# A change to a kernel

A Trainium2 kernel in raw Bass. Each change is traced through the code before it is run; then its result is given, and at the end why.

## The inputs

From the reference program:

~~~python
kernel_name = 'mk_flamingo_gated_d2_seqx_r8_72f58e'
~~~

The reference program's inputs, by name, type and shape:

~~~text
x: float32 [8, 128, 512]
ctx_4096: float32 [8, 128, 512]
mask_SxS2_bk0: bool [128, 128]
g_xattn: float32 [2]
g_ffn: float32 [2]
L0_ffn_lora_A: float32 [8, 16, 512]
L0_ffn_lora_B: float32 [8, 512, 16]
L0_ffn_W: float32 [512, 512]
L0_ffn_bias: float32 [512]
L0_ffn_lora_weights: float32 [8]
L1_xattn_w_q: float32 [512, 512]
L1_xattn_w_k: float32 [128, 512]
L1_xattn_w_v: float32 [128, 512]
L1_xattn_w_out: float32 [512, 512]
L1_ffn_A: float32 [64, 16, 512]
L1_ffn_B: float32 [64, 512, 16]
L1_ffn_Wr: float32 [64, 512]
~~~

## The kernel

This version passes the check below. Parts that the changes do not touch are left out, as marked.

~~~python
from contextlib import ExitStack
import numpy as np
import concourse.bass as bass
from concourse import mybir
F32 = mybir.dt.float32
BF16 = mybir.dt.bfloat16
F32R = mybir.dt.float32r
ALU = mybir.AluOpType
ACT = mybir.ActivationFunctionType
AX = mybir.AxisListType.X
B, S, D = 8, 128, 512
P = 128
C = D // P
PAIRS = B // 2
EPS = 1e-5
DELAYS = 9
TAKEN = -2.0 ** 127
STAND_IN = -1.5 * 2.0 ** 127
FILL = 7
HEADS, GROUPS, DH = 32, 8, 16
HPG = HEADS // GROUPS
PAIRS_G = GROUPS // 2
VW = DH + 1
SLOTS = (0, 1, 0), (0, 0, 1)
TOP_ROW = 3 * 32
STACK = TOP_ROW + 4
EXPERTS, TOPK, RANK = 64, 16, 16
KR = EXPERTS * RANK
KC = KR // P
MATS = ["FA", "FB2", "FC1", "FC2", "FO", "G1", "G2", "H1", "H2", "J1", "J2", "ID"]
# ... lines 31 to 33 left out
    re = r <= S // 2
# ... lines 35 to 59 left out
MATS = list(transform_matrices())
def flamingo_kernel(nc, x, ctx_in, mask, mask_t, gates, w_base, lora_a, lora_b, lora_w, bias, wq, wk, wv, wo,
                    moe_a, moe_b, w_router, mats, parity, out):
    with ExitStack() as st:
        def sb(name, shape, dt=F32):
            return st.enter_context(nc.sbuf_tensor(name, shape, dt))
        def sem(name):
            return st.enter_context(nc.semaphore(name))
        def sems(name):
            return [sem(f"{name}{u}") for u in (0, 1)]
        X = sb("X", [P, B, D])
# ... lines 71 to 76 left out
        par = sb("par", [P, 4])
        g_in = sb("g_in", [P, 4])
        tg = sb("tg", [P, 4])
        WQ = sb("WQ", [P, 2, C, D], F32R)
        WK = sb("WK", [P, 2, C, P], F32R)
        WV = sb("WV", [P, 2, C, P], F32R)
        WO = sb("WO", [P, 2, C, D], F32R)
# ... lines 84 to 86 left out
        ctx_s = sb("ctx_s", [P, 2, D])
        xn = sb("xn", [P, 2, D])
# ... lines 89 to 91 left out
        xT = sb("xT", [P, 2, 2, C, P], F32R)
        early = ExitStack()
        def sb1(name, shape, dt=F32):
            return early.enter_context(nc.sbuf_tensor(name, shape, dt))
        M = sb1("M", [P, len(MATS), S])
# ... lines 97 to 99 left out
        LA = sb1("LA", [P, D])
        LB = sb1("LB", [P, D])
        lw = sb1("lw", [P, 2])
        BI = sb1("BI", [P, D])
# ... lines 104 to 120 left out
        MA = sb("MA", [P, 2, C, KR], F32R)
        MB = sb("MB", [P, 2, KC, D], F32R)
        WR = sb("WR", [P, 2, C, EXPERTS], F32R)
        cT = sb("cT", [P, 2, 2, C, P], F32R)
        qp = sb("qp", [P, 2, 2, D], F32R)
        kp = sb("kp", [P, 2, 2, 2, S], F32R)
        kf = xn[:, :, 0:2 * S].rearrange("p u (e s) -> p u e s", e=2)
        qst = sb("qst", [P, 2, PAIRS_G, D], F32R)
        kst = sb("kst", [P, 2, PAIRS_G, 2, S], F32R)
        vx = sb("vx", [P, 2, GROUPS, VW])
        att, aT = xn, xT
        ET = sb("ET", [P, 4, HPG, S])
        mx = sb("mx", [P, 2, 2, PAIRS_G, HPG])
        mT = sb("mT", [HEADS, 2, 2, S], F32R)
# ... lines 135 to 137 left out
        rl = sb("rl", [P, 2, 2, EXPERTS])
        rt = sb("rt", [P, 2, 2, 8])
        re = sb("re", [P, 2, EXPERTS])
        rk = sb("rk", [P, 2, EXPERTS])
        G = sb("G", [P, 2, EXPERTS])
        rs = sb("rs", [P, 2, 4])
        bank = st.enter_context(nc.psum_tensor("bank", [P, 8, D], F32))
        x_in, ctx_ld = [sem(f"x_in{b}") for b in range(B)], sems("ctx_ld")
# ... lines 146 to 154 left out
        normed = [sem(f"normed{p}") for p in range(4)]
        x_new = [sems(f"x_new{p}_") for p in range(4)]
        b1_mm, b2_mm, a_mm, c1_mm = (sem(n) for n in ("b1_mm", "b2_mm", "a_mm", "c1_mm"))
        c2_mm, cT_mm = sems("c2_mm"), sems("cT_mm")
# ... lines 159 to 166 left out
        xT_mm = [sem(f"xT_mm{p}") for p in range(4)]
        xT_high = [sem(f"xT_high{p}") for p in range(4)]
        xT_low = [sem(f"xT_low{p}") for p in range(4)]
        y_mm = sem("y_mm")
        cT_high, cT_low, q_mm, q_high, q_low, kv_mm, k_set, k_high, k_low, v_set = (
            sem(n) for n in ("cT_high", "cT_low", "q_mm", "q_high", "q_low", "kv_mm", "k_set", "k_high", "k_low", "v_set"))
        ones_set = sem("ones_set")
        stacked, maxima_in = sems("stacked"), sems("maxima_in")
        score_mm, row_max, mT_mm, mT_high, mT_low = (sem(n) for n in ("score_mm", "row_max", "mT_mm", "mT_high", "mT_low"))
        less_mm, probs, av_mm = (sem(n) for n in ("less_mm", "probs", "av_mm"))
        inv_den, att_set, aT_mm, aT_high, aT_low, o_mm = (
            sem(n) for n in ("inv_den", "att_set", "aT_mm", "aT_high", "aT_low", "o_mm"))
# ... lines 179 to 185 left out
        N_ATTN = len(staged)
# ... lines 187 to 189 left out
        def raw_view(like):
            return raw[:, 0:like.shape[1] * like.shape[2]].rearrange("p (c n) -> p c n", c=like.shape[1])
        X_BANK, C_BANK, Q_BANK, K_BANK = (0, 4), (1, 7), (2, 0), (3, 1)
        SCORE_RING, LESS_RING, AV_BANK, SPARE = (4, 7, 2), (3, 0), (5, 6), 1
        block = st.enter_context(nc.Block())
        @block.sync
        def _(sp):
            for u in (0, 1):
                sp.sem_inc(cT_mm[u], 1)
                for p in range(4):
                    sp.sem_inc(x_new[p][u], 1)
            sp.dma_start(M[:], mats).then_inc(mats_in, 16)
            for u in (0, 1):
                sp.dma_start(ctx_s[:, u, :], ctx_in[u]).then_inc(ctx_ld[u], 16)
            for b in range(B):
                sp.dma_start(X[:, b, :], x[b]).then_inc(x_in[b], 16)
            sp.dma_start(raw_view(staged[0][0]), staged[0][0]).then_inc(raw_in, 16)
            with sp.Fori(0, PAIRS - 1) as i:
                for u in (0, 1):
                    sp.wait_ge(c2_mm[u], i + 1)
                    sp.dma_start(ctx_s[:, u, :], ctx_in[2 * i + u + 2]).then_inc(ctx_ld[u], 16)
            for n in range(1, N_ATTN):
                sp.wait_ge(raw_split, n)
                sp.dma_start(raw_view(staged[n][0]), staged[n][0]).then_inc(raw_in, 16)
            for n in range(N_ATTN, len(staged)):
                sp.wait_ge(raw_split, n)
                sp.dma_start(raw_view(staged[n][0]), staged[n][0]).then_inc(raw_in, 16)
            for u in (0, 1):
                sp.wait_ge(c2_mm[u], PAIRS)
            with sp.Fori(0, PAIRS) as i:
                for u in (0, 1):
                    sp.wait_ge(cT_mm[u], i + 1)
                    sp.dma_start(ctx_s[:, u, :], ctx_in[2 * i + u]).then_inc(ctx_ld[u], 16)
                for u in (0, 1):
                    b = 2 * i + u
                    sp.wait_ge(q_low, b + 1)
                    for slot, part in enumerate(SLOTS[0]):
                        for r in range(PAIRS_G):
                            sp.dma_start(qst[32 * slot:32 * slot + 32, u, r, :].bitcast(F32),
                                         qp[32 * r:32 * r + 32, u, part, :].bitcast(F32)).then_inc(stacked[u], 16)
                    sp.wait_ge(k_low, b + 1)
                    for slot, part in enumerate(SLOTS[1]):
                        for r in range(PAIRS_G):
                            sp.dma_start(kst[32 * slot:32 * slot + 32, u, r, :, :].bitcast(F32),
                                         kp[32 * r:32 * r + 32, u, part, :, :].bitcast(F32)).then_inc(stacked[u], 16)
                for u in (0, 1):
                    sp.wait_ge(mT_low, 2 * i + u + 1)
                    for e in (0, 1):
                        for part in (0, 1):
                            row = TOP_ROW + 2 * e + part
                            sp.dma_start(qst[row:row + 1, u, :, :].rearrange("p r (j n) -> p (r j) n", j=HPG).bitcast(F32),
                                         mT[16 * e:16 * e + 16, u, part, :].bitcast(F32)).then_inc(maxima_in[u], 16)
            with sp.Fori(0, PAIRS) as i:
                for u in (0, 1):
                    sp.wait_ge(x_new[3][u], i + 2)
                    sp.dma_start(out[2 * i + u], X[:, 2 * i + u, :]).then_inc(stored, 16)
            sp.wait_ge(stored, 16 * B)
# ... lines 247 to 255 left out
            def inverse_std(p, b, u):
                pool.wait_ge(stats_done[p], b + 1)
                pool.wait_ge(consts_set, 5)
                g.tensor_tensor(rstd[:, bass.ds(b, 1)], stats[:, b, 1:2], neg_half[:], ALU.pow).then_inc(rstd_done[p], 1)
# ... lines 260 to 303 left out
        def _(act):
# ... lines 305 to 317 left out
            def copy(dst, src):
                return a.activation(dst, src, ACT.Copy)
# ... lines 320 to 346 left out
            with act.Fori(0, PAIRS) as i:
                for u in (0, 1):
                    act.wait_ge(xT_mm[1], 2 * i + u + 1)
                    copy(xT[:, u, 0, :, :], bank[:, 4 * u, :]).then_inc(xT_high[1], 1)
            with act.Fori(0, PAIRS) as i:
                for u in (0, 1):
                    b = 2 * i + u
                    act.wait_ge(xT_mm[2], b + 1)
                    copy(xT[:, u, 0, :, :], bank[:, X_BANK[u], :]).then_inc(xT_high[2], 1)
                    act.wait_ge(cT_mm[u], i + 2)
                    copy(cT[:, u, 0, :, :], bank[:, C_BANK[u], :]).then_inc(cT_high, 1)
                for u in (0, 1):
                    b = 2 * i + u
                    act.wait_ge(q_mm, b + 1)
                    copy(qp[:, u, 0, :], bank[:, Q_BANK[u], :]).then_inc(q_high, 1)
                    act.wait_ge(k_set, 2 * b + 2)
                    copy(kp[:, u, 0, :, :], kf[:, u, :, :]).then_inc(k_high, 1)
                for u in (0, 1):
                    act.wait_ge(mT_mm, 2 * i + u + 1)
                    a.activation(mT[:, u, 0, :], bank[0:HEADS, SPARE, 0:S], ACT.Copy, scale=-1.0).then_inc(mT_high, 1)
                for u in (0, 1):
                    b = 2 * i + u
                    for n in range(GROUPS):
                        if n >= 4:
                            act.wait_ge(av_mm, GROUPS * b + n - 3)
                        act.wait_ge(less_mm, GROUPS * b + n + 1)
                        a.activation(ET[:, n % 4, :, :], bank[:, LESS_RING[n % 2], :], ACT.Exp,
                                     scale=DH ** -0.5).then_inc(probs, 1)
                        if u == 1 and n == 3:
                            act.wait_ge(aT_mm, b)
                            copy(aT[:, 0, 0, :, :], bank[:, SPARE, :]).then_inc(aT_high, 1)
                act.wait_ge(aT_mm, 2 * i + 2)
                copy(aT[:, 1, 0, :, :], bank[:, SPARE, :]).then_inc(aT_high, 1)
            with act.Fori(0, PAIRS) as i:
                for u in (0, 1):
# ... lines 382 to 394 left out
        def _(dve):
            v = nc.vector
            def settle():
                v.memset(tick[:], 0.0)
            def token_stats(p, b, u):
                settle()
                v.bn_stats(bn[:, u, :], X[:, b, :]).then_inc(bn_done[p], 1)
                dve.wait_ge(bn_done[p], b + 1)
                settle()
                v.bn_aggr(mv[:, u, :], bn[:, u, :]).then_inc(mv_done[p], 1)
                dve.wait_ge(mv_done[p], b + 1)
                v.tensor_tensor(stats[:, b, :], mv[:, u, :], zero_eps[:], ALU.add).then_inc(stats_done[p], 1)
            def low(dst, whole, high):
                return v.tensor_tensor(dst, whole, high.bitcast(F32), ALU.subtract)
            def normalise(p, b, u):
                dve.wait_ge(rstd_done[p], b + 1)
                v.tensor_scalar(xn[:, u, :], X[:, b, :], stats[:, b, 0:1], rstd[:, bass.ds(b, 1)],
                                ALU.subtract, ALU.mult).then_inc(normed[p], 1)
# ... lines 413 to 424 left out
            def correlation_products(b, u):
                k = 4 * u
                dve.wait_ge(a_mm, b + 1)
                dve.wait_ge(b1_out, b + 1)
                v.tensor_tensor(spec[u][0], bank[:, k + 2, :], B1s[u], ALU.mult).then_inc(corr_prod, 1)
                dve.wait_ge(b2_out, b + 1)
                v.tensor_tensor(spec[u][1], bank[:, k + 2, :], B2s[u], ALU.mult).then_inc(corr_prod, 1)
# ... lines 432 to 515 left out
            def attended(b, u, half):
                m = bank[:, AV_BANK[half], 0:4 * HPG * VW].rearrange("p (h w) -> p h w", w=VW)
                dve.wait_ge(av_mm, GROUPS * b + 4 * half + 4)
                v.reciprocal(iden[:, half, :], m[:, :, DH]).then_inc(inv_den, 1)
                dve.wait_ge(inv_den, 2 * b + half + 1)
                o = att[:, u, half * 256:(half + 1) * 256].rearrange("p (h w) -> p h w", w=DH)
                v.tensor_tensor(o, m[:, :, 0:DH], iden[:, half, :].unsqueeze(2).broadcast_to([P, 4 * HPG, DH]),
                                ALU.mult).then_inc(att_set, 1)
            def add_attention(i, u):
                b = 2 * i + u
                dve.wait_ge(aT_high, b + 1)
                low(aT[:, u, 1, :, :], bank[:, SPARE, :], aT[:, u, 0, :, :]).then_inc(aT_low, 1)
                dve.wait_ge(o_mm, b + 1)
                v.tensor_tensor(X[:, b, :], bank[:, SPARE, :], X[:, b, :], ALU.add).then_inc(x_new[2][u], 1)
                dve.wait_ge(x_new[2][u], i + 2)
                token_stats(3, b, u)
            with dve.Fori(0, PAIRS) as i:
                for u in (0, 1):
                    normalise(2, 2 * i + u, u)
                for u in (0, 1):
                    b = 2 * i + u
                    dve.wait_ge(xT_high[2], b + 1)
                    low(xT[:, u, 1, :, :], bank[:, X_BANK[u], :], xT[:, u, 0, :, :]).then_inc(xT_low[2], 1)
                    dve.wait_ge(cT_high, b + 1)
                    low(cT[:, u, 1, :, :], bank[:, C_BANK[u], :], cT[:, u, 0, :, :]).then_inc(cT_low, 1)
                for u in (0, 1):
                    b = 2 * i + u
                    dve.wait_ge(q_high, b + 1)
                    low(qp[:, u, 1, :], bank[:, Q_BANK[u], :], qp[:, u, 0, :]).then_inc(q_low, 1)
                    dve.wait_ge(kv_mm, b + 1)
                    for e in (0, 1):
                        v.tensor_scalar(kf[:, u, e, :], bank[:, K_BANK[u], 0:S], par[:, e:e + 1], None, ALU.mult).then_inc(k_set, 1)
                    v.tensor_copy(vx[:, u, :, 0:DH], bank[:, K_BANK[u], S:2 * S].rearrange("p (g w) -> p g w", w=DH)).then_inc(v_set, 1)
                    dve.wait_ge(k_high, b + 1)
                    low(kp[:, u, 1, :, :], kf[:, u, :, :], kp[:, u, 0, :, :]).then_inc(k_low, 1)
                for u in (0, 1):
                    b = 2 * i + u
                    for n in range(8):
                        half, r = n // 4, n % 4
                        dve.wait_ge(score_mm, 8 * b + n + 1)
                        v.reduce_max(mx[:, u, :, r, 2 * half:2 * half + 2].rearrange("p e j -> p j e"),
                                     bank[:, SCORE_RING[n % 3], :].rearrange("p (j e s) -> p j e s", j=2, e=2), AX).then_inc(row_max, 1)
                    dve.wait_ge(mT_high, b + 1)
                    v.scalar_tensor_tensor(mT[:, u, 1, :], bank[0:HEADS, SPARE, 0:S], -1.0, mT[:, u, 0, :].bitcast(F32),
                                           ALU.mult, ALU.subtract).then_inc(mT_low, 1)
                attended(2 * i, 0, 0)
                attended(2 * i, 0, 1)
                add_attention(i, 0)
                attended(2 * i + 1, 1, 0)
                attended(2 * i + 1, 1, 1)
                add_attention(i, 1)
            def choose_experts(b, u):
                s = bank[:, 4 * u + 1, 0:EXPERTS]
                dve.wait_ge(r_mm, b + 1)
                settle()
                v.max(rt[:, u, 0, :], s).then_inc(r_top, 1)
                dve.wait_ge(r_top, b + 1)
                v.tensor_scalar(rs[:, u, 0:1], rt[:, u, 0, 0:1], -1.0, None, ALU.mult).then_inc(r_neg, 1)
                v.match_replace(rl[:, u, 0, :], rt[:, u, 0, :], s, TAKEN).then_inc(r_less, 1)
                dve.wait_ge(r_less, b + 1)
                settle()
                v.max(rt[:, u, 1, :], rl[:, u, 0, :]).then_inc(r_top2, 1)
                dve.wait_ge(r_top2, b + 1)
                settle()
                v.match_replace(rl[:, u, 1, :], rt[:, u, 1, :], rl[:, u, 0, :], TAKEN).then_inc(r_less2, 1)
                dve.wait_ge(r_less2, b + 1)
                dve.wait_ge(r_exp, b + 1)
                v.scalar_tensor_tensor(rk[:, u, :], rl[:, u, 1, :], TAKEN, re[:, u, :],
                                       ALU.is_equal, ALU.mult).then_inc(r_kept, 1)
                dve.wait_ge(r_kept, b + 1)
                v.reduce_sum(rs[:, u, 1:2], rk[:, u, :], AX).then_inc(r_sum, 1)
                dve.wait_ge(r_sum, b + 1)
                v.reciprocal(rs[:, u, 2:3], rs[:, u, 1:2]).then_inc(r_inv, 1)
                dve.wait_ge(r_inv, b + 1)
                v.tensor_scalar(G[:, u, :], rk[:, u, :], rs[:, u, 2:3], None, ALU.mult).then_inc(gate_set, 1)
                dve.wait_ge(gate_set, b + 1)
                for q in (0, 1):
                    dve.wait_ge(h_mm, 2 * b + q + 1)
                    v.tensor_tensor(hg[u][:, 32 * q:32 * q + 32, :],
                                    bank[:, 4 * u + 2 + q, :].rearrange("p (k r) -> p k r", r=RANK),
                                    G[:, u, 32 * q:32 * q + 32].unsqueeze(2).broadcast_to([P, 32, RANK]),
                                    ALU.mult).then_inc(hg_set, 1)
# ... lines 598 to 614 left out
        def _(pe):
            t = nc.tensor
            def mm(o, l, r, start=True, stop=True):
                return t.matmul(o, l, r, start=start, stop=stop)
            def mm3(o, l, r, start=True, stop=True):
                mm(o, l[0], r[0], start, False)
                mm(o, l[0], r[1], False, False)
                return mm(o, l[1], r[0], False, stop)
            def transposes(o, src):
                for c in range(C):
                    last = t.transpose(o[:, c * P:(c + 1) * P], src[:, c * P:(c + 1) * P], ident)
                return last
# ... lines 627 to 689 left out
            def transposed_inputs(i, u):
                b = 2 * i + u
                pe.wait_ge(normed[2], b + 1)
                transposes(bank[:, X_BANK[u], :], xn[:, u, :]).then_inc(xT_mm[2], 1)
                pe.wait_ge(ctx_ld[u], 16 * i + 16 * PAIRS + 16)
                transposes(bank[:, C_BANK[u], :], ctx_s[:, u, :]).then_inc(cT_mm[u], 1)
            def projections(i, u):
                b = 2 * i + u
                x_parts = [[xT[:, u, w, c, :] for w in (0, 1)] for c in range(C)]
                c_parts = [[cT[:, u, w, c, :] for w in (0, 1)] for c in range(C)]
                pe.wait_ge(xT_low[2], b + 1)
                for j in range(HPG):
                    js = slice(j * P, (j + 1) * P)
                    for c in range(C):
                        last = mm3(bank[:, Q_BANK[u], js], [WQ[:, w, c, js] for w in (0, 1)], x_parts[c], c == 0, c == C - 1)
                last.then_inc(q_mm, 1)
                pe.wait_ge(cT_low, b + 1)
                for c in range(C):
                    mm3(bank[:, K_BANK[u], 0:P], [WK[:, w, c, :] for w in (0, 1)], c_parts[c], c == 0, c == C - 1)
                for c in range(C):
                    last = mm3(bank[:, K_BANK[u], P:2 * P], c_parts[c], [WV[:, w, c, :] for w in (0, 1)], c == 0, c == C - 1)
                last.then_inc(kv_mm, 1)
            def scores_for_max(i, u):
                b = 2 * i + u
                pe.wait_ge(stacked[u], 16 * 24 * i + 16 * 24)
                for n in range(8):
                    half, r = n // 4, n % 4
                    o = bank[:, SCORE_RING[n % 3], :]
                    if n >= 3:
                        pe.wait_ge(row_max, 8 * b + n - 2)
                    elif u == 1:
                        pe.wait_ge(row_max, 8 * b)
                    elif n == 0:
                        pe.wait_ge(xT_low[2], b + 2)
                    elif n == 1:
                        pe.wait_ge(cT_low, b + 2)
                    else:
                        pe.wait_ge(q_low, b + 1)
                    mm(o, ident_bf[:], never[:, 0, :].unsqueeze(1).broadcast_to([P, 4, S]), stop=False)
                    for jl in (0, 1):
                        j = 2 * half + jl
                        last = mm(o[:, jl * 256:(jl + 1) * 256], qst[0:TOP_ROW, u, r, j * P:(j + 1) * P],
                                  kst[0:TOP_ROW, u, r, :, :], False, jl == 1)
                    last.then_inc(score_mm, 1)
            def turned_maxima(i, u):
                b = 2 * i + u
                if u == 0:
                    pe.wait_ge(k_low, b + 2)
                    pe.wait_ge(v_set, b + 2)
                else:
                    pe.wait_ge(mT_low, b)
                pe.wait_ge(row_max, 8 * b + 8)
                t.transpose(bank[0:HEADS, SPARE, 0:S], mx[:, u, :, :, :].rearrange("p e r j -> p (e r j)"), ident).then_inc(mT_mm, 1)
            def scores_less_max(i, u, g):
                b = 2 * i + u
                o = bank[:, LESS_RING[g % 2], :]
                if g == 0:
                    pe.wait_ge(maxima_in[u], 64 * i + 64)
                if g >= 2:
                    pe.wait_ge(probs, GROUPS * b + g - 1)
                elif u == 1:
                    pe.wait_ge(probs, GROUPS * b)
                elif g == 0:
                    pe.wait_ge(v_set, b + 1)
                    pe.wait_ge(k_low, b + 1)
                else:
                    pe.wait_ge(q_low, b + 2)
                mm(o, ident_bf[:], never[:, 1, :].unsqueeze(1).broadcast_to([P, HPG, S]), stop=False)
                mm(o, kst[attn_rows, u, g // 2, g % 2, :], qst[attn_rows, u, g // 2, :], False, True).then_inc(less_mm, 1)
            def attend(i, u, g):
                b = 2 * i + u
                if g % 4 == 0:
                    if u == 1:
                        pe.wait_ge(att_set, 2 * b - 1 + g // 4)
                pe.wait_ge(probs, GROUPS * b + g + 1)
                for j in range(HPG):
                    at = (g % 4 * HPG + j) * VW
                    last = mm(bank[:, AV_BANK[g // 4], at:at + VW], ET[:, g % 4, j, :], vx[:, u, g, :])
                last.then_inc(av_mm, 1)
            def turned_attention(i, u):
                b = 2 * i + u
                pe.wait_ge(att_set, 2 * b + 2)
                if u == 0:
                    pe.wait_ge(mT_low, b + 2)
                else:
                    pe.wait_ge(x_new[2][0], i + 2)
                transposes(bank[:, SPARE, :], att[:, u, :]).then_inc(aT_mm, 1)
            def output_projection(i, u):
                b = 2 * i + u
                pe.wait_ge(aT_low, b + 1)
                for c in range(C):
                    last = mm3(bank[:, SPARE, :], [aT[:, u, w, c, :] for w in (0, 1)], [WO[:, w, c, :] for w in (0, 1)],
                               c == 0, c == C - 1)
                last.then_inc(o_mm, 1)
            with pe.Fori(0, PAIRS) as i:
                pe.wait_ge(x_new[2][1], i + 1)
                for u in (0, 1):
                    transposed_inputs(i, u)
                for u in (0, 1):
                    projections(i, u)
# ... lines 790 to 792 left out
                for u in (0, 1):
                    for g in range(GROUPS + 1):
                        if g < GROUPS:
                            scores_less_max(i, u, g)
                        if g > 0:
                            attend(i, u, g - 1)
                        if u == 1 and g == 2:
                            turned_attention(i, 0)
                        if u == 1 and g == 5:
                            output_projection(i, 0)
                turned_attention(i, 1)
                output_projection(i, 1)
            pe.wait_ge(raw_split, len(staged))
# ... lines 806 to 837 left out
def kernel(x, ctx_4096, mask_SxS2_bk0, g_xattn, g_ffn, L0_ffn_lora_A, L0_ffn_lora_B, L0_ffn_W, L0_ffn_bias,
# ... lines 839 to 842 left out
    def rows_by_chunk(w):
        return w.reshape(-1, P, w.shape[-1]).transpose(1, 0, 2)
# ... lines 845 to 867 left out
    for name, a in arrays.items():
        a = np.ascontiguousarray(a)
        ins[f"in_{name}"] = a
        args.append(nc.dram_tensor(f"in_{name}", a.shape, mybir.dt.from_np(a.dtype), kind="ExternalInput").ap())
    out = nc.dram_tensor("out", (B, S, D), F32, kind="ExternalOutput").ap()
# ... lines 873 to 876 left out
~~~

## The check

Each version is built for the chip and then run in the instruction-level simulator with its race detector on. The run must end, and the outputs must be finite and agree with the reference within bounds. A version can fail by a data race, a semaphore race, a deadlock, NaN or inf, wrong values, a read of memory that it has not written, or a refusal by the build. The simulator fills memory that was never written with NaN and refuses most reads of bytes that still belong to an earlier tile.

## Change 1, to the kernel above

~~~diff
--- before.py
+++ after.py
@@ -121,13 +121,14 @@
         MA = sb("MA", [P, 2, C, KR], F32R)
         MB = sb("MB", [P, 2, KC, D], F32R)
         WR = sb("WR", [P, 2, C, EXPERTS], F32R)
-        cT = sb("cT", [P, 2, 2, C, P], F32R)
-        qp = sb("qp", [P, 2, 2, D], F32R)
+        cT = sb("cT", [P, C, 2, 2, P], F32R)
+        qp = sb("qp", [P, 2, 2, HPG, S], F32R)
         kp = sb("kp", [P, 2, 2, 2, S], F32R)
-        kf = xn[:, :, 0:2 * S].rearrange("p u (e s) -> p u e s", e=2)
+        kf = sb("kf", [P, 2, 2, S])
         qst = sb("qst", [P, 2, PAIRS_G, D], F32R)
         kst = sb("kst", [P, 2, PAIRS_G, 2, S], F32R)
         vx = sb("vx", [P, 2, GROUPS, VW])
+        xT3 = xT.rearrange("p u w c n -> p (u w c n)").rearrange("p (c w u n) -> p c w u n", c=C, w=2, u=2)
         att, aT = xn, xT
         ET = sb("ET", [P, 4, HPG, S])
         mx = sb("mx", [P, 2, 2, PAIRS_G, HPG])
@@ -135,12 +136,12 @@
         iden = sb("iden", [P, 2, 4 * HPG])
         hg = [ET[:, 2 * u:2 * u + 2, :, :].rearrange("p a h (k r) -> p (a h k) r", r=RANK) for u in (0, 1)]
         hT = [qst[:, u, :, :].rearrange("p a (c n) -> p a c n", n=P).rearrange("p (w a) c n -> p w (a c) n", w=2) for u in (0, 1)]
-        rl = sb("rl", [P, 2, 2, EXPERTS])
-        rt = sb("rt", [P, 2, 2, 8])
-        re = sb("re", [P, 2, EXPERTS])
-        rk = sb("rk", [P, 2, EXPERTS])
-        G = sb("G", [P, 2, EXPERTS])
-        rs = sb("rs", [P, 2, 4])
+        rl = ctx_s[:, :, 0:2 * EXPERTS].rearrange("p u (k e) -> p u k e", k=2)
+        re, rk, G = (ctx_s[:, :, k * EXPERTS:(k + 1) * EXPERTS] for k in (2, 3, 4))
+        rt = ctx_s[:, :, 5 * EXPERTS:5 * EXPERTS + 16].rearrange("p u (k e) -> p u k e", k=2)
+        rs = ctx_s[:, :, 5 * EXPERTS + 16:5 * EXPERTS + 20]
+        q_turn = nc.dram_tensor("q_turn", (P, 2, 2, HPG * S), F32, kind="Internal").ap()
+        k_turn = nc.dram_tensor("k_turn", (P, 2, 2, 2 * S), F32, kind="Internal").ap()
         bank = st.enter_context(nc.psum_tensor("bank", [P, 8, D], F32))
         x_in, ctx_ld = [sem(f"x_in{b}") for b in range(B)], sems("ctx_ld")
         mats_in, gate_in, mask_in = sem("mats_in"), sem("gate_in"), sem("mask_in")
@@ -168,10 +169,11 @@
         xT_high = [sem(f"xT_high{p}") for p in range(4)]
         xT_low = [sem(f"xT_low{p}") for p in range(4)]
         y_mm = sem("y_mm")
-        cT_high, cT_low, q_mm, q_high, q_low, kv_mm, k_set, k_high, k_low, v_set = (
-            sem(n) for n in ("cT_high", "cT_low", "q_mm", "q_high", "q_low", "kv_mm", "k_set", "k_high", "k_low", "v_set"))
+        cT_high, cT_low, q_mm, q_high, q_low, k_mm, v_mm, k_set, k_high, k_low, v_set = (
+            sem(n) for n in ("cT_high", "cT_low", "q_mm", "q_high", "q_low", "k_mm", "v_mm", "k_set", "k_high", "k_low", "v_set"))
         ones_set = sem("ones_set")
         stacked, maxima_in = sems("stacked"), sems("maxima_in")
+        q_away, k_away = sem("q_away"), sem("k_away")
         score_mm, row_max, mT_mm, mT_high, mT_low = (sem(n) for n in ("score_mm", "row_max", "mT_mm", "mT_high", "mT_low"))
         less_mm, probs, av_mm = (sem(n) for n in ("less_mm", "probs", "av_mm"))
         inv_den, att_set, aT_mm, aT_high, aT_low, o_mm = (
@@ -189,13 +191,14 @@
         staged += [(moe_b[:, c0:c0 + 4, :], MB[:, :, c0:c0 + 4, :], 3, 2.0) for c0 in (0, 4)]
         def raw_view(like):
             return raw[:, 0:like.shape[1] * like.shape[2]].rearrange("p (c n) -> p c n", c=like.shape[1])
-        X_BANK, C_BANK, Q_BANK, K_BANK = (0, 4), (1, 7), (2, 0), (3, 1)
-        SCORE_RING, LESS_RING, AV_BANK, SPARE = (4, 7, 2), (3, 0), (5, 6), 1
+        RING, LESS_RING, AV_BANK, SPARE = (0, 1, 2), (3, 4), (5, 6), 7
+        STEPS = 2 * GROUPS
+        AHEAD = {0: ("x", 0), 1: ("x", 1), 2: ("c", 0), 4: ("c", 1), 6: ("q", 0), 9: ("q", 1), 11: ("k", 0), 13: ("v", 1)}
+        AHEAD_BANK = {("x", 0): 0, ("x", 1): 1, ("c", 0): 2, ("c", 1): 0, ("q", 0): 1, ("q", 1): 2, ("k", 0): 0, ("v", 1): 2}
         block = st.enter_context(nc.Block())
         @block.sync
         def _(sp):
             for u in (0, 1):
-                sp.sem_inc(cT_mm[u], 1)
                 for p in range(4):
                     sp.sem_inc(x_new[p][u], 1)
             sp.dma_start(M[:], mats).then_inc(mats_in, 16)
@@ -216,22 +219,25 @@
                 sp.dma_start(raw_view(staged[n][0]), staged[n][0]).then_inc(raw_in, 16)
             for u in (0, 1):
                 sp.wait_ge(c2_mm[u], PAIRS)
-            with sp.Fori(0, PAIRS) as i:
-                for u in (0, 1):
-                    sp.wait_ge(cT_mm[u], i + 1)
-                    sp.dma_start(ctx_s[:, u, :], ctx_in[2 * i + u]).then_inc(ctx_ld[u], 16)
-                for u in (0, 1):
-                    b = 2 * i + u
-                    sp.wait_ge(q_low, b + 1)
+                sp.dma_start(ctx_s[:, u, :], ctx_in[u]).then_inc(ctx_ld[u], 16)
+            def stack(pair, after_group):
+                sp.wait_ge(q_low, 2 * pair + 2)
+                sp.dma_start(q_turn, qp[:].rearrange("p w u j n -> p w u (j n)").bitcast(F32)).then_inc(q_away, 16)
+                sp.wait_ge(k_low, pair + 1)
+                sp.dma_start(k_turn, kp[:].rearrange("p w u e n -> p w u (e n)").bitcast(F32)).then_inc(k_away, 16)
+                sp.wait_ge(q_away, 16 * pair + 16)
+                for u in (0, 1):
+                    if after_group:
+                        after_group(u)
                     for slot, part in enumerate(SLOTS[0]):
-                        for r in range(PAIRS_G):
-                            sp.dma_start(qst[32 * slot:32 * slot + 32, u, r, :].bitcast(F32),
-                                         qp[32 * r:32 * r + 32, u, part, :].bitcast(F32)).then_inc(stacked[u], 16)
-                    sp.wait_ge(k_low, b + 1)
+                        sp.dma_start(qst[32 * slot:32 * slot + 32, u, :, :].bitcast(F32),
+                                     q_turn.rearrange("(r p) w u n -> w u p r n", p=32)[part, u]).then_inc(stacked[u], 16)
+                    if u == 0:
+                        sp.wait_ge(k_away, 16 * pair + 16)
                     for slot, part in enumerate(SLOTS[1]):
-                        for r in range(PAIRS_G):
-                            sp.dma_start(kst[32 * slot:32 * slot + 32, u, r, :, :].bitcast(F32),
-                                         kp[32 * r:32 * r + 32, u, part, :, :].bitcast(F32)).then_inc(stacked[u], 16)
+                        sp.dma_start(kst[32 * slot:32 * slot + 32, u, :, :, :].rearrange("p r e n -> p r (e n)").bitcast(F32),
+                                     k_turn.rearrange("(r p) w u n -> w u p r n", p=32)[part, u]).then_inc(stacked[u], 16)
+            def maxima(i):
                 for u in (0, 1):
                     sp.wait_ge(mT_low, 2 * i + u + 1)
                     for e in (0, 1):
@@ -239,6 +245,14 @@
                             row = TOP_ROW + 2 * e + part
                             sp.dma_start(qst[row:row + 1, u, :, :].rearrange("p r (j n) -> p (r j) n", j=HPG).bitcast(F32),
                                          mT[16 * e:16 * e + 16, u, part, :].bitcast(F32)).then_inc(maxima_in[u], 16)
+            stack(0, None)
+            with sp.Fori(0, PAIRS - 1) as i:
+                for u in (0, 1):
+                    sp.wait_ge(cT_mm[u], i + 1)
+                    sp.dma_start(ctx_s[:, u, :], ctx_in[2 * i + u + 2]).then_inc(ctx_ld[u], 16)
+                maxima(i)
+                stack(i + 1, lambda u: sp.wait_ge(less_mm, STEPS * i + GROUPS * (u + 1)))
+            maxima(PAIRS - 1)
             with sp.Fori(0, PAIRS) as i:
                 for u in (0, 1):
                     sp.wait_ge(x_new[3][u], i + 2)
@@ -348,35 +362,46 @@
                 for u in (0, 1):
                     act.wait_ge(xT_mm[1], 2 * i + u + 1)
                     copy(xT[:, u, 0, :, :], bank[:, 4 * u, :]).then_inc(xT_high[1], 1)
-            with act.Fori(0, PAIRS) as i:
-                for u in (0, 1):
-                    b = 2 * i + u
-                    act.wait_ge(xT_mm[2], b + 1)
-                    copy(xT[:, u, 0, :, :], bank[:, X_BANK[u], :]).then_inc(xT_high[2], 1)
-                    act.wait_ge(cT_mm[u], i + 2)
-                    copy(cT[:, u, 0, :, :], bank[:, C_BANK[u], :]).then_inc(cT_high, 1)
-                for u in (0, 1):
-                    b = 2 * i + u
-                    act.wait_ge(q_mm, b + 1)
-                    copy(qp[:, u, 0, :], bank[:, Q_BANK[u], :]).then_inc(q_high, 1)
-                    act.wait_ge(k_set, 2 * b + 2)
-                    copy(kp[:, u, 0, :, :], kf[:, u, :, :]).then_inc(k_high, 1)
+            def ahead_high(pair, item, n):
+                o = bank[:, AHEAD_BANK[item, n], :]
+                if item == "x":
+                    act.wait_ge(xT_mm[2], 2 * pair + n + 1)
+                    copy(xT3[:, :, 0, n, :], o.rearrange("p (c n) -> p c n", c=C)).then_inc(xT_high[2], 1)
+                elif item == "c":
+                    act.wait_ge(cT_mm[n], pair + 1)
+                    copy(cT[:, :, 0, n, :], o.rearrange("p (c n) -> p c n", c=C)).then_inc(cT_high, 1)
+                elif item == "q":
+                    act.wait_ge(q_mm, 2 * pair + n + 1)
+                    for u in (0, 1):
+                        copy(qp[:, 0, u, 2 * n:2 * n + 2, :],
+                             o.rearrange("p (j u n) -> p j u n", j=2, u=2)[:, :, u, :]).then_inc(q_high, 1)
+                elif item == "k":
+                    act.wait_ge(k_set, 2 * pair + 2)
+                    copy(kp[:, 0, :, :, :], kf[:]).then_inc(k_high, 1)
+            def minus_maxima(i):
                 for u in (0, 1):
                     act.wait_ge(mT_mm, 2 * i + u + 1)
                     a.activation(mT[:, u, 0, :], bank[0:HEADS, SPARE, 0:S], ACT.Copy, scale=-1.0).then_inc(mT_high, 1)
-                for u in (0, 1):
-                    b = 2 * i + u
-                    for n in range(GROUPS):
-                        if n >= 4:
-                            act.wait_ge(av_mm, GROUPS * b + n - 3)
-                        act.wait_ge(less_mm, GROUPS * b + n + 1)
-                        a.activation(ET[:, n % 4, :, :], bank[:, LESS_RING[n % 2], :], ACT.Exp,
-                                     scale=DH ** -0.5).then_inc(probs, 1)
-                        if u == 1 and n == 3:
-                            act.wait_ge(aT_mm, b)
-                            copy(aT[:, 0, 0, :, :], bank[:, SPARE, :]).then_inc(aT_high, 1)
+            def attention(i, ahead):
+                minus_maxima(i)
+                for s in range(STEPS):
+                    if s >= 4:
+                        act.wait_ge(av_mm, STEPS * i + s - 3)
+                    act.wait_ge(less_mm, STEPS * i + s + 1)
+                    a.activation(ET[:, s % 4, :, :], bank[:, LESS_RING[s % 2], :], ACT.Exp,
+                                 scale=DH ** -0.5).then_inc(probs, 1)
+                    if ahead and s in AHEAD:
+                        ahead_high(i + 1, *AHEAD[s])
+                    if s == 12:
+                        act.wait_ge(aT_mm, 2 * i + 1)
+                        copy(aT[:, 0, 0, :, :], bank[:, SPARE, :]).then_inc(aT_high, 1)
                 act.wait_ge(aT_mm, 2 * i + 2)
                 copy(aT[:, 1, 0, :, :], bank[:, SPARE, :]).then_inc(aT_high, 1)
+            for item in AHEAD.values():
+                ahead_high(0, *item)
+            with act.Fori(0, PAIRS - 1) as i:
+                attention(i, True)
+            attention(PAIRS - 1, False)
             with act.Fori(0, PAIRS) as i:
                 for u in (0, 1):
                     b = 2 * i + u
@@ -521,49 +546,82 @@
                 o = att[:, u, half * 256:(half + 1) * 256].rearrange("p (h w) -> p h w", w=DH)
                 v.tensor_tensor(o, m[:, :, 0:DH], iden[:, half, :].unsqueeze(2).broadcast_to([P, 4 * HPG, DH]),
                                 ALU.mult).then_inc(att_set, 1)
+            def attention_low(i, u):
+                dve.wait_ge(aT_high, 2 * i + u + 1)
+                low(aT[:, u, 1, :, :], bank[:, SPARE, :], aT[:, u, 0, :, :]).then_inc(aT_low, 1)
             def add_attention(i, u):
                 b = 2 * i + u
-                dve.wait_ge(aT_high, b + 1)
-                low(aT[:, u, 1, :, :], bank[:, SPARE, :], aT[:, u, 0, :, :]).then_inc(aT_low, 1)
                 dve.wait_ge(o_mm, b + 1)
                 v.tensor_tensor(X[:, b, :], bank[:, SPARE, :], X[:, b, :], ALU.add).then_inc(x_new[2][u], 1)
                 dve.wait_ge(x_new[2][u], i + 2)
                 token_stats(3, b, u)
-            with dve.Fori(0, PAIRS) as i:
-                for u in (0, 1):
-                    normalise(2, 2 * i + u, u)
-                for u in (0, 1):
-                    b = 2 * i + u
-                    dve.wait_ge(xT_high[2], b + 1)
-                    low(xT[:, u, 1, :, :], bank[:, X_BANK[u], :], xT[:, u, 0, :, :]).then_inc(xT_low[2], 1)
-                    dve.wait_ge(cT_high, b + 1)
-                    low(cT[:, u, 1, :, :], bank[:, C_BANK[u], :], cT[:, u, 0, :, :]).then_inc(cT_low, 1)
-                for u in (0, 1):
-                    b = 2 * i + u
-                    dve.wait_ge(q_high, b + 1)
-                    low(qp[:, u, 1, :], bank[:, Q_BANK[u], :], qp[:, u, 0, :]).then_inc(q_low, 1)
-                    dve.wait_ge(kv_mm, b + 1)
+            def ahead_low(pair, item, n):
+                o = bank[:, AHEAD_BANK[item, n], :]
+                if item == "x":
+                    dve.wait_ge(xT_high[2], 2 * pair + n + 1)
+                    low(xT3[:, :, 1, n, :], o.rearrange("p (c n) -> p c n", c=C), xT3[:, :, 0, n, :]).then_inc(xT_low[2], 1)
+                elif item == "c":
+                    dve.wait_ge(cT_high, 2 * pair + n + 1)
+                    low(cT[:, :, 1, n, :], o.rearrange("p (c n) -> p c n", c=C), cT[:, :, 0, n, :]).then_inc(cT_low, 1)
+                elif item == "q":
+                    dve.wait_ge(q_high, 4 * pair + 2 * n + 2)
+                    js = slice(2 * n, 2 * n + 2)
+                    for u in (0, 1):
+                        last = low(qp[:, 1, u, js, :], o.rearrange("p (j u n) -> p j u n", j=2, u=2)[:, :, u, :],
+                                   qp[:, 0, u, js, :])
+                    last.then_inc(q_low, 1)
+                elif item == "k":
+                    dve.wait_ge(k_mm, pair + 1)
                     for e in (0, 1):
-                        v.tensor_scalar(kf[:, u, e, :], bank[:, K_BANK[u], 0:S], par[:, e:e + 1], None, ALU.mult).then_inc(k_set, 1)
-                    v.tensor_copy(vx[:, u, :, 0:DH], bank[:, K_BANK[u], S:2 * S].rearrange("p (g w) -> p g w", w=DH)).then_inc(v_set, 1)
-                    dve.wait_ge(k_high, b + 1)
-                    low(kp[:, u, 1, :, :], kf[:, u, :, :], kp[:, u, 0, :, :]).then_inc(k_low, 1)
-                for u in (0, 1):
-                    b = 2 * i + u
-                    for n in range(8):
-                        half, r = n // 4, n % 4
-                        dve.wait_ge(score_mm, 8 * b + n + 1)
-                        v.reduce_max(mx[:, u, :, r, 2 * half:2 * half + 2].rearrange("p e j -> p j e"),
-                                     bank[:, SCORE_RING[n % 3], :].rearrange("p (j e s) -> p j e s", j=2, e=2), AX).then_inc(row_max, 1)
-                    dve.wait_ge(mT_high, b + 1)
-                    v.scalar_tensor_tensor(mT[:, u, 1, :], bank[0:HEADS, SPARE, 0:S], -1.0, mT[:, u, 0, :].bitcast(F32),
-                                           ALU.mult, ALU.subtract).then_inc(mT_low, 1)
-                attended(2 * i, 0, 0)
-                attended(2 * i, 0, 1)
-                add_attention(i, 0)
-                attended(2 * i + 1, 1, 0)
+                        v.tensor_scalar(kf[:, :, e, :], o[:, 0:2 * S].rearrange("p (u n) -> p u n", u=2), par[:, e:e + 1], None,
+                                        ALU.mult).then_inc(k_set, 1)
+                    values(pair, 0)
+                    dve.wait_ge(k_high, pair + 1)
+                    low(kp[:, 1, :, :, :], kf[:], kp[:, 0, :, :, :]).then_inc(k_low, 1)
+            def values(pair, u):
+                dve.wait_ge(v_mm, 2 * pair + u + 1)
+                v.tensor_copy(vx[:, u, :, 0:DH], bank[:, AHEAD_BANK["kv"[u], u], (2 + u) * S:(3 + u) * S]
+                              .rearrange("p (g w) -> p g w", w=DH)).then_inc(v_set, 1)
+            def row_maxima(b, u):
+                for n in range(8):
+                    half, r = n // 4, n % 4
+                    dve.wait_ge(score_mm, 8 * b + n + 1)
+                    v.reduce_max(mx[:, u, :, r, 2 * half:2 * half + 2].rearrange("p e j -> p j e"),
+                                 bank[:, RING[n % 3], :].rearrange("p (j e s) -> p j e s", j=2, e=2), AX).then_inc(row_max, 1)
+            def maxima_low(b, u):
+                dve.wait_ge(mT_high, b + 1)
+                v.scalar_tensor_tensor(mT[:, u, 1, :], bank[0:HEADS, SPARE, 0:S], -1.0, mT[:, u, 0, :].bitcast(F32),
+                                       ALU.mult, ALU.subtract).then_inc(mT_low, 1)
+            def attention(i, ahead):
+                row_maxima(2 * i, 0)
+                maxima_low(2 * i, 0)
+                if ahead:
+                    for u in (0, 1):
+                        normalise(2, 2 * i + 2 + u, u)
+                row_maxima(2 * i + 1, 1)
+                maxima_low(2 * i + 1, 1)
+                for s in range(STEPS):
+                    if ahead and s in AHEAD:
+                        ahead_low(i + 1, *AHEAD[s])
+                    if s in (5, 9, 13):
+                        attended(2 * i + s // 13, s // 13, (s - 5) // 4 % 2)
+                    if s == 12:
+                        attention_low(i, 0)
+                    if s == 15:
+                        add_attention(i, 0)
                 attended(2 * i + 1, 1, 1)
+                if ahead:
+                    values(i + 1, 1)
+                attention_low(i, 1)
                 add_attention(i, 1)
+            for u in (0, 1):
+                normalise(2, u, u)
+            for item in AHEAD.values():
+                ahead_low(0, *item)
+            values(0, 1)
+            with dve.Fori(0, PAIRS - 1) as i:
+                attention(i, True)
+            attention(PAIRS - 1, False)
             def choose_experts(b, u):
                 s = bank[:, 4 * u + 1, 0:EXPERTS]
                 dve.wait_ge(r_mm, b + 1)
@@ -687,44 +745,53 @@
             pe.wait_ge(ready_bf, 2)
             pe.wait_ge(ones_set, 6)
             attn_rows = slice(0, STACK)
-            def transposed_inputs(i, u):
-                b = 2 * i + u
-                pe.wait_ge(normed[2], b + 1)
-                transposes(bank[:, X_BANK[u], :], xn[:, u, :]).then_inc(xT_mm[2], 1)
-                pe.wait_ge(ctx_ld[u], 16 * i + 16 * PAIRS + 16)
-                transposes(bank[:, C_BANK[u], :], ctx_s[:, u, :]).then_inc(cT_mm[u], 1)
-            def projections(i, u):
-                b = 2 * i + u
-                x_parts = [[xT[:, u, w, c, :] for w in (0, 1)] for c in range(C)]
-                c_parts = [[cT[:, u, w, c, :] for w in (0, 1)] for c in range(C)]
-                pe.wait_ge(xT_low[2], b + 1)
-                for j in range(HPG):
-                    js = slice(j * P, (j + 1) * P)
+            def ahead_mm(pair, item, n):
+                o = bank[:, AHEAD_BANK[item, n], :]
+                if item == "x":
+                    pe.wait_ge(normed[2], 2 * pair + n + 1)
+                    transposes(o, xn[:, n, :]).then_inc(xT_mm[2], 1)
+                elif item == "c":
+                    pe.wait_ge(ctx_ld[n], 16 * pair + 16 * PAIRS + 16)
+                    if n == 1:
+                        pe.wait_ge(xT_low[2], 2 * pair + 1)
+                    transposes(o, ctx_s[:, n, :]).then_inc(cT_mm[n], 1)
+                elif item == "q":
+                    pe.wait_ge(xT_low[2], 2 * pair + 2)
+                    if n == 1:
+                        pe.wait_ge(cT_low, 2 * pair + 1)
+                    for j in (0, 1):
+                        js = slice((2 * n + j) * P, (2 * n + j + 1) * P)
+                        for c in range(C):
+                            last = mm3(o[:, j * 2 * S:(j + 1) * 2 * S], [WQ[:, w, c, js] for w in (0, 1)],
+                                       [xT3[:, c, w, :, :] for w in (0, 1)], c == 0, c == C - 1)
+                    last.then_inc(q_mm, 1)
+                elif item == "k":
+                    pe.wait_ge(cT_low, 2 * pair + 2)
+                    values_mm(o, 0)
                     for c in range(C):
-                        last = mm3(bank[:, Q_BANK[u], js], [WQ[:, w, c, js] for w in (0, 1)], x_parts[c], c == 0, c == C - 1)
-                last.then_inc(q_mm, 1)
-                pe.wait_ge(cT_low, b + 1)
+                        last = mm3(o[:, 0:2 * S], [WK[:, w, c, :] for w in (0, 1)], [cT[:, c, w, :, :] for w in (0, 1)],
+                                   c == 0, c == C - 1)
+                    last.then_inc(k_mm, 1)
+                elif item == "v":
+                    pe.wait_ge(q_low, 2 * pair + 2)
+                    values_mm(o, 1)
+            def values_mm(o, u):
                 for c in range(C):
-                    mm3(bank[:, K_BANK[u], 0:P], [WK[:, w, c, :] for w in (0, 1)], c_parts[c], c == 0, c == C - 1)
-                for c in range(C):
-                    last = mm3(bank[:, K_BANK[u], P:2 * P], c_parts[c], [WV[:, w, c, :] for w in (0, 1)], c == 0, c == C - 1)
-                last.then_inc(kv_mm, 1)
+                    last = mm3(o[:, (2 + u) * S:(3 + u) * S], [cT[:, c, w, u, :] for w in (0, 1)],
+                               [WV[:, w, c, :] for w in (0, 1)], c == 0, c == C - 1)
+                last.then_inc(v_mm, 1)
             def scores_for_max(i, u):
                 b = 2 * i + u
-                pe.wait_ge(stacked[u], 16 * 24 * i + 16 * 24)
+                pe.wait_ge(stacked[u], 16 * 6 * i + 16 * 6)
+                if u == 0:
+                    pe.wait_ge(v_set, b + 2)
                 for n in range(8):
                     half, r = n // 4, n % 4
-                    o = bank[:, SCORE_RING[n % 3], :]
+                    o = bank[:, RING[n % 3], :]
                     if n >= 3:
                         pe.wait_ge(row_max, 8 * b + n - 2)
                     elif u == 1:
                         pe.wait_ge(row_max, 8 * b)
-                    elif n == 0:
-                        pe.wait_ge(xT_low[2], b + 2)
-                    elif n == 1:
-                        pe.wait_ge(cT_low, b + 2)
-                    else:
-                        pe.wait_ge(q_low, b + 1)
                     mm(o, ident_bf[:], never[:, 0, :].unsqueeze(1).broadcast_to([P, 4, S]), stop=False)
                     for jl in (0, 1):
                         j = 2 * half + jl
@@ -734,74 +801,65 @@
             def turned_maxima(i, u):
                 b = 2 * i + u
                 if u == 0:
-                    pe.wait_ge(k_low, b + 2)
-                    pe.wait_ge(v_set, b + 2)
+                    pe.wait_ge(x_new[2][1], i + 1)
                 else:
                     pe.wait_ge(mT_low, b)
                 pe.wait_ge(row_max, 8 * b + 8)
                 t.transpose(bank[0:HEADS, SPARE, 0:S], mx[:, u, :, :, :].rearrange("p e r j -> p (e r j)"), ident).then_inc(mT_mm, 1)
-            def scores_less_max(i, u, g):
-                b = 2 * i + u
-                o = bank[:, LESS_RING[g % 2], :]
+            def scores_less_max(i, s):
+                u, g = s // GROUPS, s % GROUPS
+                o = bank[:, LESS_RING[s % 2], :]
                 if g == 0:
                     pe.wait_ge(maxima_in[u], 64 * i + 64)
-                if g >= 2:
-                    pe.wait_ge(probs, GROUPS * b + g - 1)
-                elif u == 1:
-                    pe.wait_ge(probs, GROUPS * b)
-                elif g == 0:
-                    pe.wait_ge(v_set, b + 1)
-                    pe.wait_ge(k_low, b + 1)
-                else:
-                    pe.wait_ge(q_low, b + 2)
+                if s >= 2:
+                    pe.wait_ge(probs, STEPS * i + s - 1)
                 mm(o, ident_bf[:], never[:, 1, :].unsqueeze(1).broadcast_to([P, HPG, S]), stop=False)
                 mm(o, kst[attn_rows, u, g // 2, g % 2, :], qst[attn_rows, u, g // 2, :], False, True).then_inc(less_mm, 1)
-            def attend(i, u, g):
-                b = 2 * i + u
-                if g % 4 == 0:
-                    if u == 1:
-                        pe.wait_ge(att_set, 2 * b - 1 + g // 4)
-                pe.wait_ge(probs, GROUPS * b + g + 1)
+            def attend(i, s):
+                u, g = s // GROUPS, s % GROUPS
+                if u == 1 and g % 4 == 0:
+                    pe.wait_ge(att_set, 4 * i + 1 + g // 4)
+                pe.wait_ge(probs, STEPS * i + s + 1)
                 for j in range(HPG):
                     at = (g % 4 * HPG + j) * VW
-                    last = mm(bank[:, AV_BANK[g // 4], at:at + VW], ET[:, g % 4, j, :], vx[:, u, g, :])
+                    last = mm(bank[:, AV_BANK[g // 4], at:at + VW], ET[:, s % 4, j, :], vx[:, u, g, :])
                 last.then_inc(av_mm, 1)
             def turned_attention(i, u):
-                b = 2 * i + u
-                pe.wait_ge(att_set, 2 * b + 2)
+                pe.wait_ge(att_set, 4 * i + 2 * u + 2)
                 if u == 0:
-                    pe.wait_ge(mT_low, b + 2)
+                    pe.wait_ge(mT_low, 2 * i + 2)
                 else:
                     pe.wait_ge(x_new[2][0], i + 2)
                 transposes(bank[:, SPARE, :], att[:, u, :]).then_inc(aT_mm, 1)
             def output_projection(i, u):
-                b = 2 * i + u
-                pe.wait_ge(aT_low, b + 1)
+                pe.wait_ge(aT_low, 2 * i + u + 1)
                 for c in range(C):
                     last = mm3(bank[:, SPARE, :], [aT[:, u, w, c, :] for w in (0, 1)], [WO[:, w, c, :] for w in (0, 1)],
                                c == 0, c == C - 1)
                 last.then_inc(o_mm, 1)
-            with pe.Fori(0, PAIRS) as i:
-                pe.wait_ge(x_new[2][1], i + 1)
-                for u in (0, 1):
-                    transposed_inputs(i, u)
-                for u in (0, 1):
-                    projections(i, u)
+            def attention(i, ahead):
                 for u in (0, 1):
                     scores_for_max(i, u)
                     turned_maxima(i, u)
-                for u in (0, 1):
-                    for g in range(GROUPS + 1):
-                        if g < GROUPS:
-                            scores_less_max(i, u, g)
-                        if g > 0:
-                            attend(i, u, g - 1)
-                        if u == 1 and g == 2:
-                            turned_attention(i, 0)
-                        if u == 1 and g == 5:
-                            output_projection(i, 0)
+                for s in range(STEPS):
+                    scores_less_max(i, s)
+                    if s >= 2:
+                        attend(i, s - 2)
+                    if ahead and s in AHEAD:
+                        ahead_mm(i + 1, *AHEAD[s])
+                    if s == 11:
+                        turned_attention(i, 0)
+                    if s == 14:
+                        output_projection(i, 0)
+                attend(i, STEPS - 2)
+                attend(i, STEPS - 1)
                 turned_attention(i, 1)
                 output_projection(i, 1)
+            for item in AHEAD.values():
+                ahead_mm(0, *item)
+            with pe.Fori(0, PAIRS - 1) as i:
+                attention(i, True)
+            attention(PAIRS - 1, False)
             pe.wait_ge(raw_split, len(staged))
             with pe.Fori(0, PAIRS) as i:
                 for u in (0, 1):
~~~

### Trace

1. Hunks in order. (a) `cT` becomes [P,C,2,2,P], `qp` [P,2,2,HPG,S], `kf` its own tensor, `xT3` a second view of `xT`. (b) `rl, rt, re, rk, G, rs` become views of `ctx_s`; `q_turn`, `k_turn` are DRAM. (c) `kv_mm` splits into `k_mm`, `v_mm`; `q_away`, `k_away` are new. (d) Banks: RING 0-2, LESS 3,4, AV 5,6, SPARE 7, with the AHEAD tables. (e) SP: the initial increment of `cT_mm` goes; `stack`, `maxima`, new ctx loads. (f) ACT, (g) DVE and (h) PE: pair i+1's projections run inside pair i's attention; pair 0 is a prologue, pair 3 has `ahead=False`.

2. Space per partition. `kf` adds 2048 bytes. The removed tensors were 1024+128+512+512+512+32 = 2720. The total falls by 672 bytes. Tensors after `kf` move against the early region; the waits of the left-out Pool code there cannot be checked.

3. Does the new layout compute the same Q? PE writes `o[:, j*2*S:(j+1)*2*S]` with moving `xT3[:, c, w, :, :]`, 256 columns in (u, n) order. ACT reads "(j u n)" at u into `qp[:, 0, u, 2n:2n+2, :]`. For n=1, j is 2 and 3, matching `js`. `q_turn` holds 512 columns per (p,w,u), and "(r p) w u n -> w u p r n" indexed `[part, u]` gives [32,4,512], the shape of `qst[32*slot:..., u, :, :]`. K has 256 columns in (u, n); `kf[:, :, e, :]` takes them, and `k_turn` has 2*S per (w,u). Shapes agree. V for u=0 is in bank 0 columns 256:384 and for u=1 in bank 2 columns 384:512, equal to `(2+u)*S:(3+u)*S` on DVE.

4. PSUM flags. A start clears the bits of a whole bank, as the Trainium skill's PSUM page says. In q, j=0 finishes before j=1 starts. In k, `values_mm(o, 0)` finishes before the K group starts. No partial sum is open across a start.

5. Bank reuse ahead. x0 in bank 0, then c1 after `xT_low >= 2*pair+1`, then k after `cT_low >= 2*pair+2`. x1 in bank 1, then q0 after `xT_low >= 2*pair+2`. c0 in bank 2, then q1 after `cT_low >= 2*pair+1`, then v after `q_low >= 2*pair+2`. Each low on DVE follows the ACT copy. For i=0, scores wait `stacked[0] >= 96` and `v_set >= 2`, so k_set, both values and q_low are past. At step 0 of each pair, x0 enters bank 0 after `turned_maxima(i,1)` waited `row_max >= 8b+8`.

6. Other banks. `scores_less_max` at s=2 waits probs 16i+1; at s=0 the last `attend(i-1, 15)` already waited 16i. AV bank 5 for u=1 waits `att_set >= 4i+1`, bank 6 4i+2; for u=0 the preceding `turned_attention(i-1,1)` waited 4i. SPARE: turned_maxima u=0 waits `x_new[2][1] >= i+1` (1 initially, 2 after pair 0's second add), u=1 waits `mT_low >= 2i+1`, turned_attention waits 2i+2 and then `x_new[2][0] >= i+2`. With `output_projection`'s wait `aT_low >= 2i+u+1`, these close SPARE.

7. Aliases: can `aT[:, 0]` overwrite `xT3` while q still reads it? `aT[:,0]` is the c=0,1 half of `xT3`. ACT writes it at s=12 after `aT_mm >= 2i+1`, which PE raises at step 11, after q1 at step 9. The tensor engine page says matmuls complete in program order. The next x copy waits `xT_mm[2]`, raised after `output_projection(i,1)`.

8. `att` is `xn`. Pair i+1 is normalised between the two row-max runs; pair i-1's att was read before DVE passed `o_mm`. `attended` at s=5 comes after DVE's x lows at s=0 and 1, hence after both transposes of `xn`.

9. `vx[:,0]` is rewritten by `values(i+1,0)` after v_mm from step 11; `attend(7)` was at step 9. `vx[:,1]` is rewritten after `attended(2i+1,1,1)` waited av_mm 16i+16, so all attends are done.

10. SP counts. `stacked`: three q and three k DMAs, 96 per pair, equal to `16*6*i + 16*6`. `maxima_in`: four DMAs, 64. `ctx_ld`: 64 from the first pass, 80 for pair 0, equal to 16*pair+80. Without the initial increment `cT_mm[u]` is i+1 after pair i; SP and ACT were both adjusted. The loop at i=2 loads 6 and 7, the last.

11. DRAM order. The reads of `q_turn` follow `q_away >= 16*pair+16`; `k_turn` has `k_away`. Pair i+1's write follows q_low, which depends on PE steps 6 and 9, after PE waited both stacked counts for pair i. The DMA page requires the completion semaphore, and every such path goes through one. Overwriting `qst[:,0]` waits less_mm 16i+8, `qst[:,1]` 16i+16. The maxima rows of pair i+1 are written after mT_low of that pair, later still.

12. Does DVE's first q low need its own increment? `low` for u=0 has none, and `last.then_inc(q_low, 1)` is on u=1. The PSUM page calls the VectorE queue strict FIFO, but that text is about order of issue. The vector page adds that a DRAIN is no data-visibility fence and that a following DVE read of fresh data needs a semaphore. Here the reader is SP's DMA, after completion of the later operation on the same in-order pipe. No printed line excludes a detector treating these separately, so a small risk stays.

13. Deadlock, pair i. ACT at s=4 needs attend(1), PE step 3. DVE at s=5 needs attend(3), step 5; at s=9 q_high from ACT s=9 and attend(7). PE step 11 needs cT_low from DVE s=4 and att_set 4i+2 from s=9. ACT s=11 waits k_set, DVE waits k_mm, then k_high: no cycle. ACT s=12 needs aT_mm of step 11; DVE s=12 gives aT_low; PE step 14 projects; DVE s=13 needs attend(11), step 13; s=15 needs o_mm of step 14. The tail: attended, `values(i+1,1)` on v_mm from step 13, attention_low. SP: stack(1) needs q_low 4, raised while maxima(0) is already delivered. All advance. Prologue order is equal on the three engines.

14. MoE views in `ctx_s`. The last load is read by PE's c transposes in pair 2's attention; DVE passed `cT_high` for them before `choose_experts`, and ACT wrote those cT halves. Writes precede reads under the same names: `rl` and `rt` by DVE; the `re` writer is left out. Dtype F32 is unchanged.

15. Weighing. No fault follows from the printed lines. The riskiest access is ACT's write of `aT[:,0]` over `xT3`, closed by `act.wait_ge(aT_mm, 2 * i + 1)`. The left-out early-region waits and the single q_low increment remain. The forecast is a pass.

Verdict before the run: it passes the check (chance of passing: 83 in 100).

### Result

The version passed the check.

## Why change 1 passed

A near version failed with a data race:

~~~text
PsumBankConflict: PSUM bank conflict (core 0): DVE READ(bank) and the earlier PE WRITE(bank) both use PSUM bank 0, partitions 0-31, and nothing orders them: the earlier instruction is PE instruction #404 and engine DVE is only synchronized with PE instructions through #392.
Prior Instruction I-1913 :  PE Matmult out=[dt.float32@bank_set+256:[[4096, 128], [1, 128]]] in=[dt.float32r@WV_set+384:[[1024, 128], [1, 128]], dt.float32r@cT_set+1792:[[2048, 128], [1, 128]]] start_tensor_calc=False stop_tensor_calc=True tile_size=(128, 128) tile_position=(0, 0)  update:S[v_mm]++1
[cut]
~~~

From that version to this one:

~~~diff
--- before.py
+++ after.py
@@ -768,9 +768,9 @@
                 elif item == "k":
                     pe.wait_ge(cT_low, 2 * pair + 2)
+                    values_mm(o, 0)
                     for c in range(C):
                         last = mm3(o[:, 0:2 * S], [WK[:, w, c, :] for w in (0, 1)], [cT[:, c, w, :, :] for w in (0, 1)],
                                    c == 0, c == C - 1)
                     last.then_inc(k_mm, 1)
-                    values_mm(o, 0)
                 elif item == "v":
                     pe.wait_ge(q_low, 2 * pair + 2)
~~~

The easiest break is bank 0 during item `"k"`. `AHEAD_BANK` puts K in columns 0:256 and the first V group, `o[:, (2 + u) * S:(3 + u) * S]` with u=0, in columns 256:384 of the same bank. DVE reads K after `dve.wait_ge(k_mm, pair + 1)` alone; its wait on `v_mm` comes later, in `values`. So `k_mm` must also vouch for the V matmuls. It does because `values_mm(o, 0)` is issued before the K loop and `last.then_inc(k_mm, 1)` follows that loop: matmuls complete in program order (the tensor engine page).

The near version called `values_mm(o, 0)` after the increment. Its message names PE #404, writing at `bank_set+256` from `cT_set+1792` and updating `v_mm`, with DVE synchronized only through #392. The 12 instructions from #393 to #404 fit 4 chunks of `mm3`, and offset 1792 is c=3, w=1, u=0: the last V matmul. The DVE read is not named; likely it is the `tensor_scalar` into `kf`.

The deciding rule is bank-wide: the message checks the bank, and the PSUM page says disjoint columns of one bank and quadrant still collide.

On a chip. No chip run of this version is shown, and a pass in the simulator leaves that open.

The trace in hindsight. The forecast was right, but its reasons missed the main risk. Step 4 noted that `values_mm(o, 0)` precedes K, yet used that only for accumulation flags; step 5 traced bank reuse without testing DVE's K read against the V write. Step 15 named another access as riskiest.

Step 13 is false: "ACT at s=4 needs attend(1), PE step 3". The wait is `av_mm` at 16i+1, which `attend(i, 0)` meets at PE step 2; the absence of a cycle stands.

Step 12's doubt over the single `q_low` increment is settled for the simulator. Step 2 left the early-region waits open and step 14 left the `re` writer open, both on left-out lines; the pass raised no fault there.

To carry over. When one PSUM bank and quadrant receives two matmul groups with separate semaphores, and PE does not wait for the read between them, check that the wait before the first read covers the last write of both groups, not just the columns read.
